# A change to a kernel

A Trainium2 kernel in Tile for eight cores. Each change is traced through the code before it is run; then its result is given, and at the end why.

## The inputs

From the reference program:

~~~python
kernel_name = 'mk_seq_postln_d1_jaxref_r4_2bd950'
~~~

The reference program's inputs, by name, type and shape, before any split over the cores:

~~~text
L0_attn_x: bfloat16 [2, 2048, 256]
L0_attn_time_decay: bfloat16 [256]
L0_attn_time_first: bfloat16 [256]
L0_attn_time_mix_k: bfloat16 [1, 1, 256]
L0_attn_time_mix_v: bfloat16 [1, 1, 256]
L0_attn_time_mix_r: bfloat16 [1, 1, 256]
L0_attn_Wk: bfloat16 [256, 256]
L0_attn_Wv: bfloat16 [256, 256]
L0_attn_Wr: bfloat16 [256, 256]
L0_attn_Wo: bfloat16 [256, 256]
L0_ffn_W1: bfloat16 [8, 256, 1024]
L0_ffn_b1: bfloat16 [8, 1024]
L0_ffn_W2: bfloat16 [8, 1024, 256]
L0_ffn_b2: bfloat16 [8, 256]
L0_ffn_Wg: bfloat16 [256, 8]
L0_ffn_bg: bfloat16 [8]
~~~

## The kernel

This version passes the check below.

~~~python
import numpy as np
import concourse.bass as bass
from concourse import mybir
from concourse.kernels.custom_comms.operand import get_peer_info
from concourse.libnrt import ArmIdentity
BF = mybir.dt.bfloat16
FP = mybir.dt.float32
HF = mybir.dt.float16
I32 = mybir.dt.int32
U32 = mybir.dt.uint32
ALU = mybir.AluOpType
ACT = mybir.ActivationFunctionType
ENG = mybir.EngineType
X = mybir.AxisListType.X
P = 128
T = 512
NT = 4
C = 256
E = 8
F = 1024
NEG = -1.0e30
FLOOR = -1.0e20
WARM = 7
ORDER = [0, 2, 4, 6, 1, 3, 5, 7]
def input_shard_spec():
    return {}
def _rank_table():
    tab = np.zeros((8, 32), np.float32)
    for r in range(8):
        b, q = divmod(r, 4)
        tab[r, 0] = 0.0 if q == 0 else 1.0
        for s in range(8):
            bs, qs = divmod(s, 4)
            if bs == b and qs < q:
                tab[r, 1 + s] = 512.0 * (q - 1 - qs)
                tab[r, 9 + s] = 0.0
            else:
                tab[r, 1 + s] = 0.0
                tab[r, 9 + s] = NEG
    return tab
def _to_rank0(arm):
    by_logical = {ArmIdentity(k, n=128).logical: ArmIdentity(k, n=128).pa for k in range(128)}
    rank = arm.logical % 8
    return rank, get_peer_info(arm.pa, by_logical[arm.logical - rank])
def kernel(tc, ins, outs):
    nc = tc.nc
    out = outs[0][:, :, :].flatten_outer_dims()
    x = ins["L0_attn_x"][:, :, :].flatten_outer_dims()
    tab = nc.inline_tensor(_rank_table(), name="rank_table")
    with (
        tc.sbuf_pool(name="const", bufs=1) as cp,
        tc.sbuf_pool(name="rot", bufs=2) as rp,
        tc.psum_pool(name="ps", bufs=2) as pp,
        tc.manual_schedule(),
    ):
        _body(tc, nc, ins, out, x, tab, cp, rp, pp)
def _body(tc, nc, ins, out, x, tab, cp, rp, pp):
    V, S, G, PE, Q = nc.vector, nc.scalar, nc.gpsimd, nc.tensor, nc.sync
    groups = [list(range(8))]
    def bank(tag, shape, dt=FP, bufs=2):
        return pp.tile(shape, dt, tag=tag, bufs=bufs, name="bank_" + tag)
    def sb(name, shape, dt=FP, tag=None):
        return cp.tile(shape, dt, name=name, tag=tag or name)
    xs = sb("xs", [P, NT, C], BF)
    prow = sb("prow", [6, P], BF)
    prow2 = sb("prow2", [6, P], BF)
    rt = sb("rt", [P, 32])
    wsb = {n: sb("w" + n, [P, 2, C], BF) for n in ("Wk", "Wv", "Wr", "Wo")}
    pid = Q.partition_id()
    S.preload_act_table_set("exp_and_others")
    for n in ("k", "v", "r", "o"):
        S.dma_start(wsb["W" + n][:], ins["L0_attn_W" + n][:, :].rearrange("(o p) c -> p o c", p=P))
    idf = sb("idf", [P, P])
    G.memset(idf[:], 0.0)
    G.affine_select(out=idf[:], in_=idf[:], compare_op=ALU.not_equal, fill=1.0, base=0, pattern=[[-1, P]], channel_multiplier=1)
    for j, n in enumerate(("k", "v", "r")):
        G.dma_start(prow[2 * j : 2 * j + 2, :], ins["L0_attn_time_mix_" + n][:, :, :].flatten().rearrange("(o p) -> o p", p=P))
    G.dma_start(prow2[0:2, :], ins["L0_attn_time_decay"][:].rearrange("(o p) -> o p", p=P))
    G.dma_start(prow2[2:4, :], ins["L0_attn_time_first"][:].rearrange("(o p) -> o p", p=P))
    Q.dma_start(xs[:], x[bass.ds(pid * T, T), :].rearrange("(i p) c -> p i c", p=P))
    Q.dma_start(prow2[4:6, :], x[bass.ds((pid * T + 4095) % 4096, 1), :].rearrange("a (o p) -> (a o) p", p=P))
    Q.dma_start(rt[:], tab[bass.ds(pid, 1), :].partition_broadcast(P))
    wg = sb("wg", [P, 2, E], BF)
    Q.dma_start(wg[:], ins["L0_ffn_Wg"][:, :].rearrange("(o p) e -> p o e", p=P))
    bgr = sb("bgr", [1, E], BF)
    Q.dma_start(bgr[:], ins["L0_ffn_bg"][:].unsqueeze(0))
    brow = sb("brow", [80, P], BF)
    Q.dma_start(brow[0:64, :], ins["L0_ffn_b1"][:, :].rearrange("e (f p) -> (e f) p", p=P))
    Q.dma_start(brow[64:80, :], ins["L0_ffn_b2"][:, :].rearrange("e (f p) -> (e f) p", p=P))
    w1, w2 = {}, {}
    for e in ORDER:
        w1[e] = sb(f"w1_{e}", [P, 2, F], BF)
        w2[e] = sb(f"w2_{e}", [P, 8, C], BF)
    def load_expert(e):
        Q.dma_start(w1[e][:], ins["L0_ffn_W1"][e, :, :].rearrange("(o p) f -> p o f", p=P))
        Q.dma_start(w2[e][:], ins["L0_ffn_W2"][e, :, :].rearrange("(o p) d -> p o d", p=P))
    load_expert(ORDER[0])
    load_expert(ORDER[1])
    wz = sb("wz", [P, T], BF)
    V.memset(wz[:], 0.0)
    idb = sb("idb", [P, P], BF)
    V.tensor_copy(idb[:], idf[:])
    nidb = sb("nidb", [P, P], BF)
    V.tensor_scalar_mul(nidb[:], idf[:], -1.0)
    ones = sb("ones", [P, P], BF)
    V.memset(ones[:], 1.0)
    eps = sb("eps", [P, 1])
    V.memset(eps[:], 1.0e-5)
    iot = sb("iot", [P, 1024], HF)
    G.iota(iot[:], pattern=[[1, 1024]], base=1, channel_multiplier=0, allow_small_or_imprecise_dtypes=True)
    utri = sb("utri", [P, P], BF)
    G.memset(utri[:], 1.0)
    G.affine_select(out=utri[:], in_=utri[:], compare_op=ALU.is_gt, fill=0.0, base=0, pattern=[[1, P]], channel_multiplier=-1)
    tokid = sb("tokid", [P, NT])
    G.iota(tokid[:], pattern=[[128, NT]], base=1, channel_multiplier=1, allow_small_or_imprecise_dtypes=True)
    io0 = sb("io0", [P, P], HF)
    G.iota(io0[:], pattern=[[1, P]], base=-127, channel_multiplier=0, allow_small_or_imprecise_dtypes=True)
    io128 = sb("io128", [P, 9])
    G.iota(io128[:], pattern=[[128, 9]], base=1, channel_multiplier=0, allow_small_or_imprecise_dtypes=True)
    iota8 = sb("iota8", [P, E])
    G.iota(iota8[:], pattern=[[1, E]], base=0, channel_multiplier=0, allow_small_or_imprecise_dtypes=True)
    every = [sb(f"every{i}", [P, 7, C], BF) for i in range(NT)]
    xr = sb("xr", [P, 2, C + E], BF)
    zr = sb("zr", [P, 2, C + E], BF)
    G.memset(xr[:], 0.0)
    for ct in range(2):
        G.tensor_copy(xr[:, ct, ct * P : (ct + 1) * P], idb[:])
    G.tensor_copy(xr[:, :, C : C + E], wg[:])
    sta = sb("sta", [48, P])
    str_ = sb("str_", [6, P])
    cc = tc.collective(replica_groups=groups, shared_outs=[sta[:]], sems=1)
    c1 = cc.__enter__()
    warm = bank("k", [P, T])
    for _ in range(WARM):
        PE.matmul(warm[:], lhsT=wz[:, 0:P], rhs=wz[:], start=True, stop=True)
    wA, wB, wps = {}, {}, {}
    def w_transpose(n, tag):
        wps[n] = [bank(tag, [P, C], BF) for ct in range(2)]
        for ct in range(2):
            for dt in range(2):
                PE.transpose(wps[n][ct][:, dt * P : (dt + 1) * P], wsb[n][:, dt, ct * P : (ct + 1) * P], idb[:])
        if n != "Wo":
            wA[n] = sb("wA" + n, [P, 2, C], BF)
            wB[n] = sb("wB" + n, [P, 2, C], BF)
    par = sb("par", [P, 6])
    om = sb("om", [P, 6])
    def w_mix(n, dve=(1,)):
        j = "kvr".index(n[1])
        for ct in range(2):
            m = 2 * j + ct
            for w, f in ((wA[n], par), (wB[n], om)):
                if ct in dve:
                    V.tensor_scalar_mul(w[:, ct, :], wps[n][ct][:], f[:, m : m + 1])
                else:
                    S.activation(w[:, ct, :], wps[n][ct][:], ACT.Copy, scale=f[:, m : m + 1])
    w_transpose("Wk", "m")
    pt = bank("a", [P, 6], BF)
    PE.transpose(pt[:], prow[:], idb[0:6, 0:6])
    V.tensor_copy(par[:], pt[:])
    V.tensor_scalar(om[:], par[:], -1.0, 1.0, ALU.mult, ALU.add)
    w_mix("Wk")
    xT = sb("xT", [P, 2, T + 2], BF)
    xps = []
    for ct in range(2):
        ps = bank("e", [P, T], BF)
        for i in range(NT):
            PE.transpose(ps[:, i * P : (i + 1) * P], xs[:, i, ct * P : (ct + 1) * P], idb[:])
        xps.append(ps)
    V.tensor_copy(xT[:, 0, 1 : T + 1], xps[0][:])
    S.copy(xT[:, 1, 1 : T + 1], xps[1][:])
    pt2 = bank("a", [P, 6], BF)
    PE.transpose(pt2[:], prow2[:], idb[0:6, 0:6])
    par2 = sb("par2", [P, 6])
    V.tensor_copy(par2[:], pt2[:])
    V.tensor_scalar_mul(xT[:, :, 0], par2[:, 4:6], rt[:, 0:1])
    wdec = sb("wdec", [P, 2])
    S.activation(wdec[:], par2[:, 0:2], ACT.Exp)
    V.tensor_scalar_mul(wdec[:], wdec[:], -1.0)
    wend = sb("wend", [P, 2])
    V.tensor_scalar_mul(wend[:], wdec[:], float(T))
    ramp = [sb(f"ramp{ct}", [P, T], tag=f"ramp{ct}") for ct in range(2)]
    S.activation(ramp[0][:], iot[:, 0:T], ACT.Copy, scale=wdec[:, 0:1])
    w_transpose("Wv", "m")
    w_mix("Wv")
    S.activation(ramp[1][:], iot[:, 0:T], ACT.Copy, scale=wdec[:, 1:2])
    u = par2[:, 2:4]
    ucl = sb("ucl", [P, 2])
    V.tensor_scalar(ucl[:], u, -1.0, 40.0, ALU.mult, ALU.add)
    cw = sb("cw", [P, 2, E])
    oo = sb("oo", [P, 2, E + 1])
    V.memset(oo[:, :, E : E + 1], FLOOR)
    for ct in range(2):
        V.scalar_tensor_tensor(cw[:, ct, :], rt[:, 1:9], wdec[:, ct : ct + 1], rt[:, 9:17], ALU.mult, ALU.add)
    def project(n, dt, tag, stop=True):
        ps = bank(tag, [P, T])
        ds = slice(dt * P, (dt + 1) * P)
        for ct in range(2):
            PE.matmul(ps[:], lhsT=wA[n][:, ct, ds], rhs=xT[:, ct, 1 : T + 1], start=ct == 0, stop=False)
            PE.matmul(ps[:], lhsT=wB[n][:, ct, ds], rhs=xT[:, ct, 0:T], start=False, stop=stop and ct == 1)
        return ps
    kps = [project("Wk", 0, "k"), project("Wk", 1, "k")]
    vps = [project("Wv", 0, "a")]
    w_transpose("Wr", "m")
    vps.append(project("Wv", 1, "a"))
    st = sb("st", [P, 2, 3])
    top = sb("top", [P, 2])
    no = sb("no", [P, 2])
    g = [sb(f"g{ct}", [P, T], tag=f"g{ct}") for ct in range(2)]
    ge = [sb(f"ge{ct}", [P, T], BF, tag=f"ge{ct}") for ct in range(2)]
    gv = sb("gv", [P, T], BF)
    v = [sb(f"v{ct}", [P, T], BF) for ct in range(2)]
    for ct in range(2):
        V.tensor_tensor_reduce(g[ct][:], kps[ct][:], ramp[ct][:], 1.0, NEG, ALU.subtract, ALU.max, top[:, ct : ct + 1])
        V.tensor_scalar_mul(no[:, ct : ct + 1], top[:, ct : ct + 1], -1.0)
    V.tensor_tensor(st[:, :, 0], top[:], wend[:], ALU.add)
    for ct in range(2):
        S.activation(ge[ct][:], g[ct][:], ACT.Exp, bias=no[:, ct : ct + 1], accum_out=st[:, ct, 1:2])
        S.copy(v[ct][:], vps[ct][:])
    w_mix("Wr")
    for ct in range(2):
        V.scalar_tensor_tensor(gv[:], ge[ct][:], 1.0, v[ct][:], ALU.mult, ALU.mult, accum_out=st[:, ct, 2:3])
    kbs = [project("Wk", 0, "a", stop=False)]
    stp = bank("m", [6, P])
    PE.transpose(stp[:], st[:].rearrange("p a b -> p (a b)"), idf[:])
    V.tensor_copy(str_[:], stp[:])
    inc = c1.remote_dma_broadcast_einops(sta[:], str_[:], remote_sem=c1.sems[0], repeat="R q c -> S (R q) c")
    c1.wait_inc(c1.sems[0], inc, acquire=[sta[:]])
    cc.__exit__(None, None, None)
    yst = [sb(f"yst{j}", [P, 2, T], BF) for j in range(2)]
    oL = [sb(f"oL{ct}", [P, T]) for ct in range(2)]
    th = []
    for ct in range(2):
        V.tensor_tensor_scan(oL[ct][:], wdec[:, ct : ct + 1].to_broadcast([P, T]), kps[ct][:], NEG, ALU.add, ALU.max)
    for ct in range(2):
        rps = project("Wr", ct, "m")
        t_ = sb(f"th{ct}", [P, T], BF)
        S.activation(t_[:], rps[:], ACT.Tanh, scale=0.5)
        G.tensor_scalar(t_[:], t_[:], 1.0, 1.0, ALU.add, ALU.mult)
        th.append(t_)
    kes = [project("Wk", 0, "e", stop=False)]
    S.preload_act_table_set("natural_log_exp_and_others")
    mark = sb("mark", [1, 8])
    Q.dma_start(mark[:], sta[0:1, 0:8])
    for e in ORDER[2:]:
        load_expert(e)
    sp = bank("m", [P, 48])
    PE.transpose(sp[:], sta[:], idf[0:48, 0:48])
    spv = sp[:].rearrange("p (r c k) -> p c r k", r=8, c=2)
    wps["Wo"] = bank("m", [P, 2, C], BF)
    for ct in range(2):
        for dt in range(2):
            PE.transpose(wps["Wo"][:, ct, dt * P : (dt + 1) * P], wsb["Wo"][:, dt, ct * P : (ct + 1) * P], idb[:])
    kbs.append(project("Wk", 1, "a", stop=False))
    ob = sb("ob", [P, 2, T + 2], BF)
    V.tensor_tensor(oo[:, :, 0:E], cw[:], spv[:, :, :, 0], ALU.add)
    V.reduce_max(ob[:, :, 0], oo[:], axis=X)
    for ct in range(2):
        V.scalar_tensor_tensor(ob[:, ct, 1 : T + 1], ramp[ct][:], ob[:, ct, 0:1], oL[ct][:], ALU.add, ALU.max)
        if ct == 0:
            V.tensor_tensor(oo[:], oo[:], ob[:, :, 0:1].to_broadcast([P, 2, E + 1]), ALU.subtract)
            S.activation(oo[:], oo[:], ACT.Exp)
            S.activation(zr[:, :, 0:C], wps["Wo"][:], ACT.Copy, scale=0.5)
    pq = sb("pq", [P, 2, 2, E])
    for k in range(2):
        V.tensor_tensor(pq[:, k, :, :], oo[:, :, 0:E], spv[:, :, :, 1 + k], ALU.mult)
    pq0 = sb("pq0", [P, 2, 2])
    V.reduce_sum(pq0[:], pq[:], axis=X)
    a2p = []
    for ct in range(2):
        if ct == 1:
            kes.append(project("Wk", 1, "e", stop=False))
        cur, nxt = ob[:, ct, 0:T], ob[:, ct, 1 : T + 1]
        ap_ = bank("k", [P, T])
        PE.matmul(kbs[ct][:], lhsT=nidb[:], rhs=nxt, start=False, stop=True)
        PE.matmul(ap_[:], lhsT=idb[:], rhs=cur, start=True, stop=False)
        PE.matmul(ap_[:], lhsT=nidb[:], rhs=nxt, start=False, stop=True)
        PE.matmul(kes[ct][:], lhsT=nidb[:], rhs=cur, start=False, stop=True)
        a2p.append(ap_)
    a2 = [sb(f"a2{ct}", [P, T], tag=f"g{ct}") for ct in range(2)]
    b2 = [sb(f"b2{ct}", [P, T], BF) for ct in range(2)]
    ee = [sb(f"ee{ct}", [P, T], BF, tag=f"ge{ct}") for ct in range(2)]
    bv = [sb(f"bv{ct}", [P, T], BF) for ct in range(2)]
    ev = [sb(f"ev{ct}", [P, T], BF) for ct in range(2)]
    qp = [sb(f"qp{ct}", [P, 2, T + 2], BF) for ct in range(2)]
    den = [sb(f"den{ct}", [P, T], BF) for ct in range(2)]
    lden = [sb(f"lden{ct}", [P, T], tag=f"ramp{ct}") for ct in range(2)]
    rec = [sb(f"rec{ct}", [P, T], BF) for ct in range(2)]
    thr = [sb(f"thr{ct}", [P, T], BF) for ct in range(2)]
    num = [sb(f"num{ct}", [P, T], BF) for ct in range(2)]
    z = [sb(f"z{ct}", [P, T], BF) for ct in range(2)]
    def scan(ct, k, add):
        V.tensor_tensor_scan(qp[ct][:, k, 1 : T + 1], a2[ct][:], add[:], pq0[:, k, ct : ct + 1], ALU.mult, ALU.add)
    for ct in range(2):
        G.tensor_copy(qp[ct][:, :, 0], pq0[:, :, ct])
        S.activation(b2[ct][:], kbs[ct][:], ACT.Exp)
        S.activation(a2[ct][:], a2p[ct][:], ACT.Exp, bias=wdec[:, ct : ct + 1])
        V.tensor_scalar(kes[ct][:, 0:1], kes[ct][:, 0:1], ucl[:, ct : ct + 1], None, ALU.min)
        S.activation(ee[ct][:], kes[ct][:], ACT.Exp, bias=u[:, ct : ct + 1])
        if ct == 0:
            wot = sb("wot", [P, 2, C], BF)
            S.activation(wot[:], wsb["Wo"][:], ACT.Copy, scale=0.5)
            V.tensor_tensor(bv[0][:], b2[0][:], v[0][:], ALU.mult)
            scan(0, 0, b2[0])
            V.tensor_scalar_min(ee[0][:], ee[0][:], 1.0e18)
            G.tensor_tensor(ev[0][:], ee[0][:], v[0][:], ALU.mult)
            V.tensor_tensor(den[0][:], qp[0][:, 0, 0:T], ee[0][:], ALU.add)
            scan(0, 1, bv[0])
    G.tensor_tensor(bv[1][:], b2[1][:], v[1][:], ALU.mult)
    wogp = bank("m", [P, 2, E])
    for ct in range(2):
        for dt in range(2):
            PE.matmul(wogp[:, ct, :], lhsT=wot[:, dt, ct * P : (ct + 1) * P], rhs=wg[:, dt, :], start=dt == 0, stop=dt == 1)
    S.copy(zr[:, :, C : C + E], wogp[:])
    gp = bank("m", [P, 2, E])
    for dt in range(2):
        PE.matmul(gp[:, 0, :], lhsT=ones[:], rhs=wg[:, dt, :], start=dt == 0, stop=dt == 1)
    PE.matmul(gp[:, 1, :], lhsT=ones[0:1, :], rhs=bgr[:], start=True, stop=True)
    gsb = sb("gsb", [P, 2, E])
    S.activation(gsb[:, 0, :], gp[:, 0, :], ACT.Copy, scale=-1.0)
    S.copy(gsb[:, 1, :], gp[:, 1, :])
    bt = bank("m", [P, 80], BF)
    PE.transpose(bt[:], brow[:], idb[0:80, 0:80])
    bias = sb("bias", [P, 80])
    S.copy(bias[:], bt[:])
    def warm(k, rhs=None):
        ps = bank("e", [P, T])
        for _ in range(k):
            PE.matmul(ps[:], lhsT=wz[:, 0:P], rhs=wz[:] if rhs is None else rhs, start=True, stop=True)
    aps = []
    for i in range(NT):
        ps = bank("mk"[i % 2], [P, C + E])
        for ct in range(2):
            PE.matmul(ps[:], lhsT=xT[:, ct, 1 + i * P : 1 + (i + 1) * P], rhs=xr[:, ct, :], start=ct == 0, stop=False)
        aps.append(ps)
    warm(7)
    S.activation(lden[0][:], den[0][:], ACT.Ln)
    S.activation(rec[0][:], lden[0][:], ACT.Exp, scale=-1.0)
    scan(1, 0, b2[1])
    V.tensor_scalar_min(ee[1][:], ee[1][:], 1.0e18)
    V.tensor_tensor(den[1][:], qp[1][:, 0, 0:T], ee[1][:], ALU.add)
    S.activation(lden[1][:], den[1][:], ACT.Ln)
    S.activation(rec[1][:], lden[1][:], ACT.Exp, scale=-1.0)
    G.tensor_tensor(num[0][:], qp[0][:, 1, 0:T], ev[0][:], ALU.add)
    G.tensor_tensor(ev[1][:], ee[1][:], v[1][:], ALU.mult)
    G.tensor_tensor(thr[0][:], th[0][:], rec[0][:], ALU.mult)
    scan(1, 1, bv[1])
    V.tensor_tensor(num[1][:], qp[1][:, 1, 0:T], ev[1][:], ALU.add)
    V.tensor_tensor(thr[1][:], th[1][:], rec[1][:], ALU.mult)
    V.tensor_tensor(z[1][:], num[1][:], thr[1][:], ALU.mult)
    V.tensor_tensor(z[0][:], num[0][:], thr[0][:], ALU.mult)
    for t_ in (*yst, *every):
        G.memset(t_[:], 0.0)
    x1 = sb("x1", [P, NT, C], BF)
    mv = sb("mv", [P, NT, 2])
    rstd = sb("rstd", [P, NT])
    nmr = sb("nmr", [P, NT])
    for dt in (1, 0):
        for i in range(NT):
            PE.matmul(aps[i][:], lhsT=z[dt][:, i * P : (i + 1) * P], rhs=zr[:, dt, :], start=False, stop=dt == 0)
    warm(14)
    def bc_t(a, n=NT):
        return a.unsqueeze(2).to_broadcast([P, n, E])
    def bc_e(a, n=NT):
        return a.unsqueeze(1).to_broadcast([P, n, E])
    lg = sb("lg", [P, NT, E])
    tmp = sb("tmp", [P, NT, E])
    mx = sb("mx", [P, NT, E])
    ix = sb("ix", [P, NT, E], U32)
    bst = sb("bst", [P, NT, 6])
    for i in range(NT):
        V.bn_stats(bst[:, i, :], aps[i][:, 0:C])
    for i in range(NT):
        V.bn_aggr(mv[:, i, :], bst[:, i, :])
    S.activation(rstd[:], mv[:, :, 1], ACT.Ln, bias=eps[:])
    S.activation(rstd[:], rstd[:], ACT.Exp, scale=-0.5)
    for i in range(NT):
        V.scalar_tensor_tensor(lg[:, i, :], gsb[:, 0, :], mv[:, i, 0:1], aps[i][:, C : C + E], ALU.mult, ALU.add)
    V.scalar_tensor_tensor(nmr[:], mv[:, :, 0], -1.0, rstd[:], ALU.mult, ALU.mult)
    V.tensor_tensor(lg[:], lg[:], bc_t(rstd[:]), ALU.mult)
    V.tensor_tensor(lg[:], lg[:], bc_e(gsb[:, 1, :]), ALU.add)
    for i in range(NT):
        S.activation(x1[:, i, :], aps[i][:, 0:C], ACT.Identity, scale=rstd[:, i : i + 1], bias=nmr[:, i : i + 1])
    S.preload_act_table_set("gelu_and_others")
    for i in range(NT):
        V.max(mx[:, i, :], lg[:, i, :])
    for i in range(NT):
        V.max_index(ix[:, i, :], mx[:, i, :], lg[:, i, :])
    oh = sb("oh", [P, 2, NT, E])
    for k in range(2):
        V.tensor_tensor(oh[:, k, :, :], bc_e(iota8[:]), bc_t(ix[:, :, k]), ALU.is_equal)
    mask = sb("mask", [P, NT, E], BF)
    V.tensor_tensor(mask[:], oh[:, 0, :, :], oh[:, 1, :, :], ALU.add)
    cntp = bank("a", [P, E])
    for i in range(NT):
        PE.matmul(cntp[:], lhsT=ones[:], rhs=mask[:, i, :], start=i == 0, stop=i == NT - 1)
    posp = bank("a", [P, NT, E])
    for i in range(NT):
        for j in range(i):
            PE.matmul(posp[:, i, :], lhsT=ones[:], rhs=mask[:, j, :], start=j == 0, stop=False)
        PE.matmul(posp[:, i, :], lhsT=utri[:], rhs=mask[:, i, :], start=i == 0, stop=True)
    warm(3)
    cnti = sb("cnti", [1, E], I32)
    V.tensor_scalar_max(cnti[:], cntp[0:1, :], 1.0)
    lpos = sb("lpos", [P, NT, E])
    V.scalar_tensor_tensor(lpos[:], posp[:], 1.0, mask[:], ALU.add, ALU.mult)
    ds_ = {}
    def one_hot(n):
        ds_[n] = d = rp.tile([P, NT, T], BF, name="d")
        for i in range(NT):
            V.tensor_scalar(d[:, i, :].shape_from_register(shp["dve", ORDER[n]]), iot[:, 0:T].shape_from_register(shp["dve", ORDER[n]]), lpos[:, i, ORDER[n] : ORDER[n] + 1], None, ALU.is_equal)
    skip = "a count of at most 512 tokens, clamped to 1 from below"
    _, cv = nc.values_load_multi_w_load_instructions(cnti[0:1, :], engines=[ENG.PE, ENG.Activation, ENG.DVE], min_val=1, max_val=512, skip_runtime_bounds_check_because=skip)
    shp = {}
    def shapes(n):
        e = ORDER[n]
        for eng, nm in ((PE, "pe"), (S, "act"), (V, "dve")):
            r_ = eng.shape_register(e)
            eng.move_shape([r_], [[(1, cv[e])]])
            shp[nm, e] = r_
    xgs = {}
    def gather(n, h):
        e = ORDER[n]
        if h == 0:
            xgs[n] = rp.tile([P, 2, T], BF, name="xg")
        ps = bank("m", [P, T])
        for i in range(NT):
            PE.matmul(ps[:].shape_from_register(shp["pe", e]), lhsT=x1[:, i, h * P : (h + 1) * P], rhs=ds_[n][:, i, :].shape_from_register(shp["pe", e]), start=i == 0, stop=i == NT - 1)
        if n == 0 and h == 1:
            S.activation(xgs[n][:, h, :].shape_from_register(shp["act", e]), ps[:].shape_from_register(shp["act", e]), ACT.Copy)
        else:
            V.tensor_copy(xgs[n][:, h, :].shape_from_register(shp["dve", e]), ps[:].shape_from_register(shp["dve", e]))
    shapes(0)
    one_hot(0)
    gather(0, 0)
    gather(0, 1)
    warm(2)
    shapes(1)
    one_hot(1)
    cnts = sb("cnts", [P, E])
    incl = sb("incl", [P, E])
    sto = sb("sto", [P, E])
    sti = sb("sti", [1, E], I32)
    gpos = sb("gpos", [P, NT, E])
    gk = sb("gk", [P, 2, NT])
    gm = sb("gm", [P, 2, NT])
    wk = sb("wk", [P, 2, NT])
    ge8 = sb("ge8", [P, 8, 9])
    bh = sb("bh", [P, 2, NT, 8])
    tg = sb("tg", [P, 2, NT, E])
    tw = sb("tw", [P, 2, NT, 8, 2], HF)
    by_order = dict(two=2)
    V.tensor_copy(cnts[:].rearrange("p (two a) -> p two a", **by_order), cntp[:].rearrange("p (a two) -> p two a", **by_order))
    sv = {}
    def starts():
        V.tensor_tensor_scan(incl[:], ones[:, 0:E], cnts[:], 0.0, ALU.mult, ALU.add)
        V.tensor_tensor(sto[:].rearrange("p (a two) -> p two a", **by_order), incl[:].rearrange("p (two a) -> p two a", **by_order), cnts[:].rearrange("p (two a) -> p two a", **by_order), ALU.subtract)
        V.tensor_copy(sti[:], sto[0:1, :])
        skip = "a prefix sum of the 1024 choices"
        _, regs = nc.values_load_multi_w_load_instructions(sti[0:1, :], engines=[ENG.Pool], min_val=0, max_val=1024, skip_runtime_bounds_check_because=skip)
        sv.update(enumerate(regs))
    def last_start():
        _, regs = nc.values_load_multi_w_load_instructions(sti[0:1, 7:8], engines=[ENG.DVE], min_val=0, max_val=1024, skip_runtime_bounds_check_because="a prefix sum of the 1024 choices")
        sv["last"] = regs[0]
    dg = sb("dg", [P, 2, NT, P], HF)
    tws = sb("tws", [P, 8, 2])
    dT = sb("dT", [P, 8, T], BF)
    def slots_a():
        V.tensor_tensor(gpos[:], lpos[:], bc_e(sto[:]), ALU.add)
        for k in range(2):
            V.tensor_tensor(tmp[:], gpos[:], oh[:, k, :, :], ALU.mult)
            V.reduce_sum(gk[:, k, :], tmp[:], axis=X)
    def slots_a():
        G.tensor_tensor(wk[:, 1, :], mx[:, :, 1], mx[:, :, 0], ALU.subtract)
        G.tensor_tensor(gpos[:], lpos[:], bc_e(sto[:]), ALU.add)
        for k in range(2):
            G.tensor_tensor(tg[:, k, :, :], gpos[:], oh[:, k, :, :], ALU.mult)
    def slots_b():
        V.reduce_sum(gk[:], tg[:], axis=X)
        V.tensor_tensor(ge8[:], gk[:].rearrange("p k i -> p (k i)").unsqueeze(2).to_broadcast([P, 8, 9]), io128[:].unsqueeze(1).to_broadcast([P, 8, 9]), ALU.is_ge)
        V.reduce_sum(gm[:].rearrange("p k i -> p (k i)"), ge8[:], axis=X)
        V.scalar_tensor_tensor(gm[:], gm[:], -128.0, gk[:], ALU.mult, ALU.add)
        S.activation(wk[:, 1, :], wk[:, 1, :], ACT.Tanh, scale=0.5)
        G.tensor_scalar(wk[:, 0, :], wk[:, 1, :], -0.5, 0.5, ALU.mult, ALU.add)
        G.tensor_scalar(wk[:, 1, :], wk[:, 1, :], 0.5, 0.5, ALU.mult, ALU.add)
        G.tensor_tensor(bh[:].rearrange("p k i b -> p (k i) b"), ge8[:, :, 0:8], ge8[:, :, 1:9], ALU.subtract)
        for k in range(2):
            G.tensor_tensor(tw[:, k, :, :, 0], bh[:, k, :, :], tokid[:].unsqueeze(2).to_broadcast([P, NT, 8]), ALU.mult)
            G.tensor_tensor(tw[:, k, :, :, 1], bh[:, k, :, :], wk[:, k, :].unsqueeze(2).to_broadcast([P, NT, 8]), ALU.mult)
    def slots_e(k, i):
        V.tensor_scalar(dg[:, k, i, :], io0[:], gm[:, k, i : i + 1], None, ALU.is_equal)
    def slots_c():
        twp = bank("m", [P, 8, 2])
        for k in range(2):
            for i in range(NT):
                PE.matmul(twp[:], lhsT=dg[:, k, i, :], rhs=tw[:, k, i, :, :], start=k == 0 and i == 0, stop=k == 1 and i == NT - 1)
        V.tensor_copy(tws[:], twp[:])
    def slots_d(b):
        V.tensor_scalar(dT[:, b, :], iot[:, 0:T], tws[:, b, 0:1], tws[:, b, 1:2], ALU.is_equal, ALU.mult)
    extra = {n: [] for n in range(E)}
    extra[0] = [starts, slots_a]
    extra[1] = [lambda: None, lambda: None, slots_b]
    extra[2] = [lambda: [slots_e(0, i) for i in range(NT)], lambda: [slots_e(1, i) for i in range(NT)]]
    extra[3] = [slots_c]
    for b in range(8):
        extra[4 + b // 3].append(lambda b=b: slots_d(b))
    extra[6].append(last_start)
    ys = sb("ys", [P, 2, 1024 + T], BF)
    cc = tc.collective(replica_groups=groups, shared_outs=[t[:] for t in every], sems=NT)
    c2 = cc.__enter__()
    yp, a = {}, {}
    def mm1(n, f):
        e = ORDER[n]
        if f == 0:
            yp[n] = [bank("ae"[n % 2], [P, T]) for h in range(2)]
        hp = bank("kkm"[(8 * n + f + 1) % 3], [P, T])
        for h in range(2):
            PE.matmul(hp[:].shape_from_register(shp["pe", e]), lhsT=w1[e][:, h, f * P : (f + 1) * P], rhs=xgs[n][:, h, :].shape_from_register(shp["pe", e]), start=h == 0, stop=h == 1)
        a[n, f] = t_ = rp.tile([P, T], BF, tag="a", bufs=6, name="a")
        S.activation(t_[:].shape_from_register(shp["act", e]), hp[:].shape_from_register(shp["act", e]), ACT.Gelu if e % 2 == 0 else ACT.Silu, bias=bias[:, e * 8 + f : e * 8 + f + 1])
    def mm2(n, f):
        e = ORDER[n]
        for h in range(2):
            PE.matmul(yp[n][h][:].shape_from_register(shp["pe", e]), lhsT=w2[e][:, f, h * P : (h + 1) * P], rhs=a[n, f][:].shape_from_register(shp["pe", e]), start=f == 0, stop=f == 7)
    def y_out(n):
        e = ORDER[n]
        yt_ = yst[n % 2]
        for h in range(2):
            V.tensor_scalar(yt_[:, h, :].shape_from_register(shp["dve", e]), yp[n][h][:].shape_from_register(shp["dve", e]), bias[:, 64 + 2 * e + h : 65 + 2 * e + h], None, ALU.add)
        if n < E - 1:
            G.tensor_copy(ys[:, :, bass.ds(sv[e], T)], yt_[:])
        else:
            V.tensor_copy(ys[:, :, bass.ds(sv["last"], T)], yt_[:])
    LAG = 2
    for s in range(8 * E + LAG):
        n, f = divmod(s, 8)
        if s == 8 * 4 + 2:
            gather(5, 0)
            gather(5, 1)
        if n < E:
            mm1(n, f)
        if n < E - 1 and f in (2, 4) and n != 4:
            gather(n + 1, f // 4)
        if s >= LAG:
            mm2(*divmod(s - LAG, 8))
        if f == 5 and 0 < n:
            y_out(n - 1)
        if n < E - 2 and f == 5:
            shapes(n + 2)
            one_hot(n + 2)
        if n < E and f in (5, 6, 7) and extra[n]:
            extra[n].pop(0)()
    y_out(E - 1)
    def warm_end(k):
        ps = bank("k", [P, T])
        for _ in range(k):
            PE.matmul(ps[:], lhsT=wz[:, 0:P], rhs=wz[:], start=True, stop=True)
    warm_end(5)
    yt = sb("yt", [P, 8, C], BF)
    for b in range(8):
        ps = bank("ke"[b % 2], [P, C], BF)
        for h in range(2):
            PE.transpose(ps[:, h * P : (h + 1) * P], ys[:, h, b * P : (b + 1) * P], idb[:])
        (V.tensor_copy if b % 2 == 0 else S.copy)(yt[:, b, :], ps[:])
    S.preload_act_table_set("natural_log_exp_and_others")
    mine = [sb(f"mine{i}", [P, C], BF) for i in range(NT)]
    mv2 = sb("mv2", [P, NT, 2])
    rs2 = sb("rs2", [P, NT])
    pso = []
    for i in range(NT):
        ps = bank("ma"[i % 2], [P, C])
        PE.matmul(ps[:], lhsT=idb[:], rhs=x1[:, i, :], start=True, stop=False)
        for b in range(8):
            PE.matmul(ps[:], lhsT=dT[:, b, i * P : (i + 1) * P], rhs=yt[:, b, :], start=False, stop=b == 7)
        pso.append(ps)
    def finish(i):
        V.tensor_scalar(mine[i][:], pso[i][:], mv2[:, i, 0:1], rs2[:, i : i + 1], ALU.subtract, ALU.mult)
        Q.dma_start(out[i * P : (i + 1) * P, :], mine[i][:])
        for arm in tc.SwitchCoreId([ENG.Pool], n=128):
            rank, to = _to_rank0(arm)
            if rank:
                c2.remote_dma(every[i][:, rank - 1, :], mine[i][:], remote_sem=c2.sems[i], pid=to.peer_pid, routing_id=to.peer_routing_id, dma_engine_mask=to.peer_dma_mask)
            else:
                if i == 0:
                    c2.wait_entry_barrier(synchronizes=[])
                c2.wait_inc(c2.sems[i], 3 * 16 + 4 * 8, acquire=[every[i][:]])
    for i in range(NT):
        bs = rp.tile([P, 6], FP, name="bs")
        V.bn_stats(bs[:], pso[i][:])
        V.bn_aggr(mv2[:, i, :], bs[:])
        S.activation(rs2[:, i : i + 1], mv2[:, i, 1:2], ACT.Ln, bias=eps[:])
        S.activation(rs2[:, i : i + 1], rs2[:, i : i + 1], ACT.Exp, scale=-0.5)
        if i:
            finish(i - 1)
    finish(NT - 1)
    for i in range(NT):
        Q.dma_start(out[T:, :].rearrange("(r t) c -> t r c", t=T)[i * P : (i + 1) * P, :, :], every[i][:])
    cc.__exit__(None, None, None)
~~~

## The check

Each version is built for the chip and then run in the instruction-level simulator with its race detector on. The run must end, and the outputs must be finite and agree with the reference within bounds. A version can fail by a data race, a semaphore race, a deadlock, NaN or inf, wrong values, a read of memory that it has not written, or a refusal by the build. The simulator fills memory that was never written with NaN and refuses most reads of bytes that still belong to an earlier tile. Tile gives a tile its slot at its first write; tiles of one tag take their slots in the order in which the code first writes them, while other ready work may be reordered; a deadlock over slots is found when the kernel is built. The race detector takes semaphore waits and drains, with what follows from them, as order. Queue order serves between TensorE's matmuls and transposes, except in the row-tile case below; on another engine it does not order a compute instruction's write after an earlier compute instruction's read, whatever the distance. It also counts as data races, when nothing orders them, two engines on one PSUM bank and 32-partition quadrant, reads included; two matmuls from different row tiles of one tiling mode into one bank and quadrant; and two Pool instructions in which different Q7 cores both read or both write the same 16 partitions, the cores being counted from each operand's start partition. A wait on an engine's compute instruction covers its earlier compute instructions. Most reads of SBUF or PSUM bytes last written under another tensor's name are refused, padding included.

## Change 1, to the kernel above

~~~diff
--- before.py
+++ after.py
@@ -459,8 +459,8 @@
         _, regs = nc.values_load_multi_w_load_instructions(sti[0:1, :], engines=[ENG.Pool], min_val=0, max_val=1024, skip_runtime_bounds_check_because=skip)
         sv.update(enumerate(regs))
     def last_start():
-        _, regs = nc.values_load_multi_w_load_instructions(sti[0:1, 7:8], engines=[ENG.DVE], min_val=0, max_val=1024, skip_runtime_bounds_check_because="a prefix sum of the 1024 choices")
-        sv["last"] = regs[0]
+        _, regs = nc.values_load_multi_w_load_instructions(sti[0:1, 7:8], engines=[ENG.Activation, ENG.DVE], min_val=0, max_val=1024, skip_runtime_bounds_check_because="a prefix sum of the 1024 choices")
+        sv["act"] = sv["dve"] = regs[0]
     dg = sb("dg", [P, 2, NT, P], HF)
     tws = sb("tws", [P, 8, 2])
     dT = sb("dT", [P, 8, T], BF)
@@ -504,6 +504,16 @@
     for b in range(8):
         extra[4 + b // 3].append(lambda b=b: slots_d(b))
     extra[6].append(last_start)
+    yt = sb("yt", [P, 8, C], BF)
+    def y_turn(half):
+        for j in range(2):
+            ps = bank("a" if half == 0 else "ke"[j], [P, 2, C], BF)
+            for b in range(2):
+                for h in range(2):
+                    c = (4 * half + 2 * j + b) * P
+                    PE.transpose(ps[:, b, h * P : (h + 1) * P], ys[:, h, c : c + P], idb[:])
+            b = 4 * half + 2 * j
+            (S.copy if half == 1 and j == 1 else V.tensor_copy)(yt[:, b : b + 2, :], ps[:])
     ys = sb("ys", [P, 2, 1024 + T], BF)
     cc = tc.collective(replica_groups=groups, shared_outs=[t[:] for t in every], sems=NT)
     c2 = cc.__enter__()
@@ -523,13 +533,15 @@
             PE.matmul(yp[n][h][:].shape_from_register(shp["pe", e]), lhsT=w2[e][:, f, h * P : (h + 1) * P], rhs=a[n, f][:].shape_from_register(shp["pe", e]), start=f == 0, stop=f == 7)
     def y_out(n):
         e = ORDER[n]
-        yt_ = yst[n % 2]
-        for h in range(2):
-            V.tensor_scalar(yt_[:, h, :].shape_from_register(shp["dve", e]), yp[n][h][:].shape_from_register(shp["dve", e]), bias[:, 64 + 2 * e + h : 65 + 2 * e + h], None, ALU.add)
-        if n < E - 1:
+        b = [bias[:, 64 + 2 * e + h : 65 + 2 * e + h] for h in range(2)]
+        if n == E - 1:
+            V.tensor_scalar(ys[:, 0, bass.ds(sv["dve"], T)], yp[n][0][:], b[0], None, ALU.add)
+            S.activation(ys[:, 1, bass.ds(sv["act"], T)], yp[n][1][:], ACT.Identity, bias=b[1])
+        else:
+            yt_ = yst[n % 2]
+            for h in range(2):
+                V.tensor_scalar(yt_[:, h, :].shape_from_register(shp["dve", e]), yp[n][h][:].shape_from_register(shp["dve", e]), b[h], None, ALU.add)
             G.tensor_copy(ys[:, :, bass.ds(sv[e], T)], yt_[:])
-        else:
-            V.tensor_copy(ys[:, :, bass.ds(sv["last"], T)], yt_[:])
     LAG = 2
     for s in range(8 * E + LAG):
         n, f = divmod(s, 8)
@@ -547,36 +559,59 @@
         if n < E - 2 and f == 5:
             shapes(n + 2)
             one_hot(n + 2)
+        if s == 8 * E - 1:
+            y_turn(0)
         if n < E and f in (5, 6, 7) and extra[n]:
             extra[n].pop(0)()
-    y_out(E - 1)
-    def warm_end(k):
-        ps = bank("k", [P, T])
-        for _ in range(k):
-            PE.matmul(ps[:], lhsT=wz[:, 0:P], rhs=wz[:], start=True, stop=True)
-    warm_end(5)
-    yt = sb("yt", [P, 8, C], BF)
-    for b in range(8):
-        ps = bank("ke"[b % 2], [P, C], BF)
-        for h in range(2):
-            PE.transpose(ps[:, h * P : (h + 1) * P], ys[:, h, b * P : (b + 1) * P], idb[:])
-        (V.tensor_copy if b % 2 == 0 else S.copy)(yt[:, b, :], ps[:])
-    S.preload_act_table_set("natural_log_exp_and_others")
     mine = [sb(f"mine{i}", [P, C], BF) for i in range(NT)]
+    bs2 = sb("bs2", [P, NT, 6])
     mv2 = sb("mv2", [P, NT, 2])
     rs2 = sb("rs2", [P, NT])
-    pso = []
-    for i in range(NT):
-        ps = bank("ma"[i % 2], [P, C])
+    nm2 = sb("nm2", [P, NT])
+    pso = {}
+    def pre(i):
+        pso[i] = ps = bank("mmaa"[i], [P, C])
         PE.matmul(ps[:], lhsT=idb[:], rhs=x1[:, i, :], start=True, stop=False)
-        for b in range(8):
-            PE.matmul(ps[:], lhsT=dT[:, b, i * P : (i + 1) * P], rhs=yt[:, b, :], start=False, stop=b == 7)
-        pso.append(ps)
+        for b in range(4):
+            PE.matmul(ps[:], lhsT=dT[:, b, i * P : (i + 1) * P], rhs=yt[:, b, :], start=False, stop=False)
+    def post(i):
+        for b in range(4, 8):
+            PE.matmul(pso[i][:], lhsT=dT[:, b, i * P : (i + 1) * P], rhs=yt[:, b, :], start=False, stop=b == 7)
+    def stats(i):
+        V.bn_stats(bs2[:, i, :], pso[i][:])
+        V.bn_aggr(mv2[:, i, :], bs2[:, i, :])
+        S.activation(rs2[:, i : i + 1], mv2[:, i, 1:2], ACT.Ln, bias=eps[:])
+        S.activation(rs2[:, i : i + 1], rs2[:, i : i + 1], ACT.Exp, scale=-0.5)
     def finish(i):
-        V.tensor_scalar(mine[i][:], pso[i][:], mv2[:, i, 0:1], rs2[:, i : i + 1], ALU.subtract, ALU.mult)
+        if i % 2 == 0:
+            V.tensor_scalar(mine[i][:], pso[i][:], mv2[:, i, 0:1], rs2[:, i : i + 1], ALU.subtract, ALU.mult)
+        else:
+            V.scalar_tensor_tensor(nm2[:, i : i + 1], mv2[:, i, 0:1], -1.0, rs2[:, i : i + 1], ALU.mult, ALU.mult)
+            S.activation(mine[i][:], pso[i][:], ACT.Identity, scale=rs2[:, i : i + 1], bias=nm2[:, i : i + 1])
+    y_out(E - 1)
+    S.preload_act_table_set("natural_log_exp_and_others")
+    pre(0)
+    pre(1)
+    y_turn(1)
+    pre(2)
+    post(0)
+    post(1)
+    pre(3)
+    post(2)
+    post(3)
+    stats(0)
+    stats(1)
+    finish(0)
+    stats(2)
+    finish(1)
+    stats(3)
+    finish(2)
+    finish(3)
+    for i in range(NT):
         Q.dma_start(out[i * P : (i + 1) * P, :], mine[i][:])
-        for arm in tc.SwitchCoreId([ENG.Pool], n=128):
-            rank, to = _to_rank0(arm)
+    for arm in tc.SwitchCoreId([ENG.Pool], n=128):
+        rank, to = _to_rank0(arm)
+        for i in range(NT):
             if rank:
                 c2.remote_dma(every[i][:, rank - 1, :], mine[i][:], remote_sem=c2.sems[i], pid=to.peer_pid, routing_id=to.peer_routing_id, dma_engine_mask=to.peer_dma_mask)
             else:
@@ -584,14 +619,5 @@
                     c2.wait_entry_barrier(synchronizes=[])
                 c2.wait_inc(c2.sems[i], 3 * 16 + 4 * 8, acquire=[every[i][:]])
     for i in range(NT):
-        bs = rp.tile([P, 6], FP, name="bs")
-        V.bn_stats(bs[:], pso[i][:])
-        V.bn_aggr(mv2[:, i, :], bs[:])
-        S.activation(rs2[:, i : i + 1], mv2[:, i, 1:2], ACT.Ln, bias=eps[:])
-        S.activation(rs2[:, i : i + 1], rs2[:, i : i + 1], ACT.Exp, scale=-0.5)
-        if i:
-            finish(i - 1)
-    finish(NT - 1)
-    for i in range(NT):
         Q.dma_start(out[T:, :].rearrange("(r t) c -> t r c", t=T)[i * P : (i + 1) * P, :, :], every[i][:])
     cc.__exit__(None, None, None)
~~~

### Trace

1. Hunks in order.
 - `last_start`: loads `sti[0:1, 7:8]` into Activation and DVE registers, kept as `sv["act"]` and `sv["dve"]`.
 - `yt` is moved up. The new `y_turn(half)` uses PSUM tag "a" (half 0) or "k"/"e" (half 1), with bf16 tiles [P,2,C], and reads `ys` and writes `yt`.
 - `y_out(7)`: no staging in `yst`. DVE and ACT read `yp[7][h][:]` and write `ys[:, h, ds(start, 512)]`.
 - Loop: `y_turn(0)` at s == 63. `warm_end` and the old transposes are removed.
 - Tail: `pre`/`post`/`stats`/`finish` use tags "mmaa", with new tiles `bs2` and `nm2`. The output DMAs leave `finish`, and one switch on core id replaces four.

2. `last_start`. `extra[6]` is `[slots_d(6), slots_d(7), last_start]`, popped at f = 5, 6, 7, so it runs at s = 55. `y_out(7)` is called after the loop, so both keys exist. Like `cv`, one value serves several engines. With a maximum of 1024, 1024+512 = 1536, which is the width of `ys`. In bounds.

3. Does `y_turn(0)` read `ys` columns 0..511 too early? `y_out(6)` runs at s = 61 (n=7, f=5), before s = 63. Expert 7 receives at most 512 of the 1024 choices, because a token's two experts differ. Its start is therefore at least 512, and it never writes columns 0..511. Expert 0 starts at 0 and writes 512 columns from `yst`, which `G.memset(t_[:], 0.0)` filled, so every byte read was written under `ys`. The later dynamic writes to `ys` are traced against the PE reads, and Tile supplies those waits.

4. Slots of `y_turn(0)`. `yp[n]` takes "ae"[n%2], so `yp[6]` holds both "a" slots. The two `V.tensor_scalar` of `y_out(6)` at s = 61 release them, before the two new "a" tiles at s = 63. Each is 2*256*2 = 1024 bytes, inside one bank. The copies into `yt[:, 0:4, :]` release them again for `pre(2)` and `pre(3)`. No cycle there.

5. `y_out(7)`. The old read was `yp[n][h][:].shape_from_register(shp["dve", e])`, which covers only the count of expert 7. The new reads are `yp[n][0][:]` on DVE and `yp[n][1][:]` on ACT: 512 columns each. Who writes those 512 columns in the tile `yp[7][h]`? The only writer is `mm2(7, f)`: `PE.matmul(yp[n][h][:].shape_from_register(shp["pe", e]), ... start=f == 0, stop=f == 7)`. It writes c = clamped count columns, `move_shape([r_], [[(1, cv[e])]])`, 1 <= c <= 512. With 1024 choices over eight experts the mean is 128. For c = 128, columns 128..511 of both tiles get no write from them.

6. What lies in those columns? `yp[7]` has tag "e" (7%2 = 1), and its two slots held `yp[5]`, before it `yp[3]`, `yp[1]`, and the full-width tiles of `warm`. So the bytes are not NaN from virgin memory; they were last written through earlier tiles. `first_mm` does not help: as the Trainium skill's PSUM page states, it clears bits and not data, and bytes the matmul does not write keep their old content.

7. Would the surplus harm the values? Expert 7 starts at 1024-c when c was not clamped, so columns c..511 land at `ys` 1024 and beyond, and `y_turn(1)` stops at 1023. On the chip the results would be right. The check, however, refuses this read of bytes that still belong to an earlier tile, before any question of values.

8. Does the shared name save it? `bank` passes `name="bank_" + tag`, so all tiles of "e" ask for the same name. They are nevertheless separate `pp.tile` calls, and `yp[5]` is an earlier tile than `yp[7]`. Whether the builder makes the names distinct is not in the printed lines. The other partial-width reads, those of `xgs`, `ds_` and `a` among them, carry the shape register, and the one full-width read, `yt_[:]`, is of a fixed tile zeroed beforehand. Only c = 512 would avoid the surplus read altogether.

9. Engines in `y_out(7)`: V reads `yp[7][0]` and S reads `yp[7][1]`, different banks. The outputs are bf16 in SBUF on different rows h. Legal and free of a bank conflict.

10. Tail slots. `pre(0)` and `pre(1)` take the two "m" banks once the last `hp` and slot tiles are read. `y_turn(1)` takes "k" and "e"; "e" waits for the read of `yp[7]`, which precedes it in the code. `pre(2)`/`pre(3)` take "a". Each accumulation group has its own bank, `start=True` in `pre`, `stop=b == 7` in `post`, and `yt[:, 4:8]` is written by `y_turn(1)` before `post(0)`. Closed.

11. `finish`. Odd i computes `nm2 = -mean*rs` and then `x*rs + nm2`, equal to the even form. `stats(i)` precedes `finish(i)` for all four. `Identity` ran earlier after the same natural-log set was preloaded.

12. Communication. In one switch, ranks 1..7 send four tiles, each after `mine[i]` is written. Rank 0 runs `wait_entry_barrier` at i = 0 and waits on `c2.sems[i]` for 3*16+4*8 = 80 as before, so each semaphore gets the same increments. The final Q DMAs follow the `acquire`. Closed.

13. Weighing. The schedule, slots and semaphores close. What remains is the full-width read of `yp[7]`, certain on every schedule whenever expert 7 has fewer than 512 tokens. The expected result is a refused read of an earlier tile's bytes in `y_out(7)`. The reservation is the common name of the banks: if the simulator counted them as one tensor, the surplus would be harmless.

Verdict before the run: it reads memory that it has not written, or goes out of bounds (chance of passing: 30 in 100).

### Result

The version read memory that it had not written, or went out of bounds.

~~~text
concourse.bass_interp.WorkerFailure: Worker process crashed during simulation: 1 (exit code 1), 2 (exit code 1), 3 (exit code 1), 4 (exit code 1), 5 (exit code 1), 6 (exit code 1), 7 (exit code 1), 8 (exit code 1)
Worker 1 raised RuntimeError: Attempt to read data for psum tensor bank_e_1351 (id: 127) accessed memory that's potentially conflicting with
- bank_e_599 (line 61, id: 38)
- bank_e_991 (line 61, id: 78)
- bank_e_1180 (line 61, 
~~~

## Trying a fix

Steps 5 to 8 found it: bank_e_1351 (id 127) fits yp[7], written only to expert 7's count but read 512 wide. bank_e_599, bank_e_991 and bank_e_1180 are earlier "e" tiles, distinct despite the common name; the list is cut. Every column must be written under yp[7] first.

~~~diff
--- before.py
+++ after.py
@@ -523,4 +523,7 @@
         if f == 0:
             yp[n] = [bank("ae"[n % 2], [P, T]) for h in range(2)]
+            if n == E - 1:
+                for h in range(2):
+                    V.memset(yp[n][h][:], 0.0)
         hp = bank("kkm"[(8 * n + f + 1) % 3], [P, T])
         for h in range(2):
~~~

Both memsets fill 512 fp32 columns, one whole bank each, before mm2(7, 0). That matmul has start=True and overwrites its columns; the rest stay zero and are read legally, landing at ys column 1024 or beyond. The slots are free after y_out(5) at s = 53, before s = 56. No space is added. The dynamic ACT write into ys and the regrouped tail have not yet run, so a hidden second fault is the main risk. Chance of passing: 80 in 100.

The patched version passed the check.

The run confirms that the patched version passes the check; it was not run on a chip. For the check the patch cures the fault. "Every column must be written under yp[7] first" is too strong: only the columns that are read must be, and the kernel before the change passed with the same two reads narrowed by the shape register. The direct writes into `ys` stay. The price is two memsets on DVE, for which `mm2(7, 0)` has to wait.

## Why change 1 failed

The rule is the checker's: most reads of bytes last written under another tensor's name are refused. The kernel before the change was protected by `shape_from_register(shp["dve", e])` on the same read, which kept it to the columns that `mm2` had written. Counting the `bank` calls in the order of the code, the 127th is `yp[7][0]` (id 127), so the refused read is the one on DVE.

By the code a chip's result would not suffer (not run): the surplus lands at `ys` column 1024 or later, and `y_turn` reads columns 0 to 1023.

On a chip. Only the checker objects to this; by the code and the pages no harm to the result on a chip follows (not run).

The trace in hindsight. Steps 5 to 7 decided it, and they hold. Recounted: a tile [P,2,C] in bf16 is 1024 bytes, 1024+512 = 1536, 3*16+4*8 = 80, `y_out(6)` at s = 61, and a start of at least 512 for the last expert. The doubt of step 8, whether the shared name makes the slots one tensor, rested on builder behaviour that is not printed; the message settles it, since each tile has its own number. The failing run does not show the closing of the tail in steps 10 to 12, but the patched version keeps those lines, and the direct writes into `ys`, and passes.

To carry over. When a change drops a shape register from the read of a rotating tile, compare the width read with the width written under that same tile, by whatever instruction. Most reads of surplus columns that never reach the output are still refused by the checker if those columns belong to an earlier tile.
